# A change to a kernel

A Trainium2 kernel in Tile. Each change is traced through the code before it is run; then its result is given, and at the end why.

## The inputs

From the reference program:

~~~python
kernel_name = 'mk_adj_preln_d2_adj_512_dbc679'
def setup_inputs(seed: int = 0):
    np.random.seed(seed)
    _w = jnp.asarray
    def _rec_inputs():
        import jax
        import jax.numpy as jnp
        _gk = jax.random.key(seed)
        x = -0.0002928 + 1 * jax.random.normal(jax.random.fold_in(_gk, 1), (4096, 512), jnp.float32)
        _a = jax.random.bernoulli(jax.random.fold_in(_gk, 2), 0.0078125, (4096, 4096))
        _a = jnp.logical_or(_a, jnp.swapaxes(_a, -1, -2))
        _a = jnp.logical_or(_a, jnp.eye(4096, dtype=bool))
        _af = _a.astype(jnp.float32)
        _af = _af * jax.random.uniform(jax.random.fold_in(_gk, 3), (4096, 4096), jnp.float32, 0.05, 5.41998)
        adj = _af
        return x, adj
    x, adj = _rec_inputs()
    def _L0_gnn_setup():
        import jax, jax.numpy as jnp
        import numpy as np
        N = 8192
        D = 512
        key = jax.random.key(seed)
        ks = jax.random.split(key, 6)
        s = 1.0 / np.sqrt(D)
        return {'x': jax.random.normal(ks[0], (N, D), jnp.float32), 'spatial_encoding': jax.random.normal(ks[1], (N, N), jnp.float32), 'edge_encoding': jax.random.normal(ks[2], (N, N), jnp.float32), 'Wq': jax.random.normal(ks[3], (D, D), jnp.float32) * s, 'bq': jnp.zeros((D,), jnp.float32), 'Wk': jax.random.normal(ks[4], (D, D), jnp.float32) * s, 'bk': jnp.zeros((D,), jnp.float32), 'Wv': jax.random.normal(ks[5], (D, D), jnp.float32) * s, 'bv': jnp.zeros((D,), jnp.float32)}
    _L0_gnn_all = _L0_gnn_setup()
    _L0_gnn_in = {k: v for k, v in _L0_gnn_all.items() if k in ('Wq', 'bq', 'Wk', 'bk', 'Wv', 'bv', )}
    del _L0_gnn_all
    def _L1_gnn_setup():
        import jax, jax.numpy as jnp
        import numpy as np
        N, IN_DIM, OUT_DIM, NHEAD = (4096, 512, 64, 8)
        LK_ALPHA = 0.2
        EPS = 1e-06
        NEG_FILL = -32768.0
        key = jax.random.key(seed)
        kx, kw, ka1, ka2, kg = jax.random.split(key, 5)
        x = jax.random.normal(kx, (N, IN_DIM), dtype=jnp.float32)
        lim_w = 1.414 * np.sqrt(6.0 / (IN_DIM + OUT_DIM * NHEAD))
        W = jax.random.uniform(kw, (IN_DIM, OUT_DIM * NHEAD), minval=-lim_w, maxval=lim_w, dtype=jnp.float32)
        lim_a = 1.414 * np.sqrt(6.0 / (OUT_DIM + NHEAD))
        a1 = jax.random.uniform(ka1, (OUT_DIM, NHEAD), minval=-lim_a, maxval=lim_a, dtype=jnp.float32)
        a2 = jax.random.uniform(ka2, (OUT_DIM, NHEAD), minval=-lim_a, maxval=lim_a, dtype=jnp.float32)
        adj = (jax.random.uniform(kg, (N, N)) < 0.05).astype(jnp.float32)
        adj = jnp.maximum(adj, jnp.eye(N, dtype=jnp.float32))
        graph = adj
        mask = adj.astype(bool)
        a_ln = jnp.ones((OUT_DIM,), dtype=jnp.float32)
        b_ln = jnp.zeros((OUT_DIM,), dtype=jnp.float32)
        return {'x': x, 'graph': graph, 'mask': mask, 'W': W, 'a1': a1, 'a2': a2, 'a_ln': a_ln, 'b_ln': b_ln}
    _L1_gnn_all = _L1_gnn_setup()
    _L1_gnn_in = {k: v for k, v in _L1_gnn_all.items() if k in ('W', 'a1', 'a2', 'a_ln', 'b_ln', )}
    del _L1_gnn_all
    return {
        "x": x,
        "adj": adj,
        "L0_gnn_Wq": _L0_gnn_in["Wq"],
        "L0_gnn_bq": _L0_gnn_in["bq"],
        "L0_gnn_Wk": _L0_gnn_in["Wk"],
        "L0_gnn_bk": _L0_gnn_in["bk"],
        "L0_gnn_Wv": _L0_gnn_in["Wv"],
        "L0_gnn_bv": _L0_gnn_in["bv"],
        "L1_gnn_W": _L1_gnn_in["W"],
        "L1_gnn_a1": _L1_gnn_in["a1"],
        "L1_gnn_a2": _L1_gnn_in["a2"],
        "L1_gnn_a_ln": _L1_gnn_in["a_ln"],
        "L1_gnn_b_ln": _L1_gnn_in["b_ln"],
    }
~~~

## The kernel

This version passes the check below. Parts that the changes do not touch are left out, as marked.

~~~python
import math
from contextlib import ExitStack
import concourse.bass as bass
import concourse.tile as tile
from concourse import mybir
from concourse.bass import ts
from concourse.masks import make_identity
from concourse._compat import with_exitstack
F32 = mybir.dt.float32
BF16 = mybir.dt.bfloat16
AF = mybir.ActivationFunctionType
ALU = mybir.AluOpType
AX = mybir.AxisListType
PSUM = bass.MemoryType.PSUM
DRAM = bass.MemoryType.DRAM
P = 128
N = 4096
D = 512
NH = 8
HD = 64
NB = N // P
SB = 4
# ... lines 23 to 30 left out
GC = 512
NI = N // GC
HG = 4
# ... lines 34 to 87 left out
):
    nc = tc.nc
    seq = tc.keep_in_program_order
# ... lines 91 to 95 left out
    const = ctx.enter_context(tc.tile_pool(name="const", bufs=1))
# ... lines 97 to 99 left out
    ident_b = const.tile([P, P], BF16, name="ident_b")
# ... lines 101 to 104 left out
    HB = HD + 1
    back = const.tile([P, 2, HB], F32, name="back")
# ... lines 107 to 125 left out
        seq(nc.sync.dma_start(out=ap[ic, n // 2, :, :, n % 2], in_=rows[:, :, ts(n, P)]))
# ... lines 127 to 137 left out
    def means(pool, rows, name, mv=None, some=range(SB)):
# ... lines 139 to 197 left out
    prep = ctx.enter_context(tc.tile_pool(name="prep", bufs=1))
# ... lines 199 to 215 left out
    def weigh_weights():
        for k in range(KC):
            for e in range(2):
                for g in range(2):
# ... lines 220 to 227 left out
                    first = D // 2 + e * (NH // 2)
# ... lines 229 to 261 left out
    with tc.tile_pool(name="rows_in", bufs=2) as rows_in, tc.tile_pool(
        name="early", bufs=2
    ) as early, tc.tile_pool(name="kv", bufs=1) as kv:
        aa.extend(kv.tile([P, NH, HD], F32, name=f"a{e}_sb") for e in (1, 2))
        v = kv.tile([P, NB, D], F32, name="v")
        TILES = [(ic, jt) for ic in range(NI) for jt in range(NB)]
        n_tiles = len(TILES)
        raws, queries_of = {}, {}
        def load_blocks(t, rows):
            for q in range(SB):
                seq(nc.sync.dma_start(
                    out=t[q * R : (q + 1) * R],
                    in_=rows[:, ts(q, P)].rearrange("(m r) c -> r m c", r=R),
# ... lines 275 to 277 left out
        def load_adj0(s):
            ic, jt = TILES[s]
            ag = rows_in.tile([P, GC // R, P], F32, name="ag", tag="ag", bufs=2)
            load_blocks(ag, adj[ts(ic, GC), ts(jt // SB, GC)])
# ... lines 282 to 284 left out
        def load_chunk(ic, queue, factors=range(7)):
            loaded = queries_of.setdefault(ic, [])
            for f in factors:
                qt = early.tile([P, GC], F32, name="qt", tag="qt", bufs=11)
                seq(queue.dma_start(out=qt, in_=q_d[ic, :, f].rearrange("p k i -> p (k i)")))
                loaded.append(qt)
        H = GC // 2
# ... lines 292 to 315 left out
        with tc.tile_pool(name="proj_v", bufs=1) as pv, tc.tile_pool(
            name="proj_c", bufs=1
        ) as pc, tc.tile_pool(name="proj", bufs=2) as work, tc.tile_pool(name="proj_ps", bufs=2, space=PSUM) as psum:
# ... lines 319 to 332 left out
            def roots(sb):
                mv = mvs.pop(sb)
# ... lines 335 to 341 left out
            def scale(sb):
                rstd, shift = of_rows.pop(sb)
# ... lines 344 to 352 left out
            def hidden(sb, xt):
                h, sums = hidden_tiles(sb)
                for k in range(KC):
                    pt = psum.tile([P, 512], F32, name="pt", tag="pt", bufs=4)
                    for b in range(SB):
                        seq(nc.tensor.transpose(pt[:, ts(b, P)], xt[:, b, ts(k, P)], ident))
                    seq(nc.scalar.activation(
                        rows_of_sources(h[:, k, :]),
                        pt.rearrange("p (q c r) -> p q c r", c=SB, r=R), AF.Relu,
# ... lines 362 to 397 left out
            def seven(sides, weights, operands, out_of, add_bias, between):
                seen = set()
                banks = {}
                for stage_ in STAGES:
                    for u in range(2):
                        for bank, a, b, start, to in stage_:
                            if bank + str(u) not in banks or (bank == "Z" and start):
                                banks[bank + str(u)] = psum.tile(
# ... lines 406 to 408 left out
                            for k in range(2):
                                one, two = operands(sides[a], weights[b], k, u)
                                seq(nc.tensor.matmul(
                                    m, one, two, start=start and k == 0, stop=k == 1,
                                    skip_group_check=not start,
# ... lines 414 to 421 left out
                    if between:
                        between.pop(0)()
            def values_of(sb, between):
                def add_bias(o, m, to, u):
                    seq(nc.vector.tensor_add(o, m, bv_sb[:, ts(int(to[1]) - 1, H)]))
                seven(
                    hidden_sides(sb), wv, lambda a, b, k, u: (a[:, k, u, :], b[:, k, :]),
                    lambda to, u: v[:, sb * SB + 2 * u + int(to[0]) - 1, ts(int(to[1]) - 1, H)],
                    add_bias, between,
# ... lines 431 to 444 left out
            def queries(sb, between):
# ... lines 446 to 454 left out
                seven(
                    hidden_sides(sb), wa, lambda a, b, k, u: (b[:, k, ts(u, P)], a[:, k]),
                    out_of, add_bias, between,
# ... lines 458 to 482 left out
            def turn_weights(name, k, copy):
                pt = psum.tile([P, 512], F32, name="pw", tag="pt", bufs=4)
                for c in range(SB):
                    seq(nc.tensor.transpose(pt[:, ts(c, P)], raw[name][:, k, ts(c, P)], ident))
                seq(copy(turned[name][:, :, ts(k, P)], pt.rearrange("p (c i) -> p c i", c=SB)))
            def calls(f, *each):
                return [lambda a=a: f(*a) for a in each]
            ats = [early.tile([P, GC], F32, name="at", tag="qt", bufs=11) for _ in range(3)]
            for k in range(KC):
                turn_weights("k", k, nc.vector.tensor_copy if k % 2 else nc.scalar.copy)
            for k in range(2):
                turn_weights("q", k, nc.vector.tensor_copy if k % 2 else nc.scalar.copy)
            for k in range(KC):
                pa = psum.tile([P, 512], F32, name="pa", tag="XZ"[k % 2], bufs=2)
# ... lines 497 to 501 left out
                if k + 2 < KC:
                    turn_weights("q", k + 2, nc.scalar.copy)
                elif k + 1 < KC:
# ... lines 505 to 513 left out
            hidden(0, xts.pop(0))
# ... lines 515 to 536 left out
            for sb in range(NS):
# ... lines 538 to 554 left out
                if sb + 1 < NS:
                    hidden(sb + 1, xts.pop(sb + 1))
                if sb + 1 < NS:
                    queries(sb, ahead_of(sb + 2))
                else:
                    firsts = [t.rearrange("p h e -> p (h e)") for t in aa] + [bv_sb, ats[0]]
                    queries(sb, [
                        lambda s=s: turn_blocks(firsts[s], raws.pop(s), s) for s in range(SB)
                    ])
                    assert next(rest, None) is None and next(vectors, None) is None
        with tc.tile_pool(name="turns", bufs=6) as turns, tc.tile_pool(
            name="attn", bufs=2
        ) as work, tc.tile_pool(name="attn_ps", bufs=2, space=PSUM) as psum:
            later = {}
            turned, probs, sums, rows_of, totals = {}, {}, {}, {}, {}
            xz = psum.tile([P, 2, H], F32, name="XZ", tag="XZ", bufs=1)
# ... lines 571 to 578 left out
            def swap(s):
                turned[s] = turns.tile([P, GC], F32, name="aT", tag="aT", bufs=6)
                if s >= SB:
                    turn_blocks(turned[s], raws.pop(s), TILES[s][1] % SB)
            def for_layer_1(s):
                ic, jt = TILES[s]
# ... lines 585 to 589 left out
                nc.sync.dma_start(out=nT_d[jt, :, ts(ic, GC)], in_=ng)
                nc.sync.dma_start(out=gT_d[jt, :, ts(ic, GC)], in_=gs)
            def product(out, s, name_a, name_b, start):
                ic, jt = TILES[s]
                sides = zip(side_a(jt // SB, jt % SB // 2, name_a), side_b(ic, name_b))
                for k, (a, b) in enumerate(sides):
                    seq(nc.tensor.matmul(
                        out, a, b, start=start and k == 0, stop=k == 1,
                        skip_group_check=not start,
# ... lines 599 to 606 left out
            def exponent0(s):
                p = turned.pop(s)
                seq(nc.scalar.activation(p, p, AF.Exp, scale=2.0))
                probs[s] = p
            def pair_sums(s):
                ic, jt = TILES[s]
                (a11, a21), (a12, a22) = [
                    [p[:, ts(j, H)] for j in range(2)] for p in (probs.pop(s), probs.pop(s + 1))
# ... lines 615 to 623 left out
                if jt == 0:
# ... lines 625 to 632 left out
                one, two, t = v[:, jt, :], v[:, jt + 1, :], tv.pop(s)
# ... lines 634 to 637 left out
            def weighted(s, *which):
                ic, jt = TILES[s]
                for i, u in which:
                    if jt == 0 and u == 0:
                        sums.setdefault(ic, {})[i] = psum.tile(
# ... lines 643 to 645 left out
                    seq(nc.tensor.matmul(
                        sums[ic][i][:, u, :], a[:, ts(u, P)], b,
                        start=jt == 0 and u == 0, stop=jt == NB - 2,
                        skip_group_check=u == 1,
                    ))
            def stage(s, n, w):
# ... lines 652 to 658 left out
                elif n == 1:
# ... lines 660 to 663 left out
                elif n == 2:
# ... lines 665 to 673 left out
            def chunk_end(s, ic):
                rows = prep.tile([P, SB, D], F32, name="x1", tag="x1", bufs=1)
                c11, c12, c21, c22 = [
                    rows[:, 2 * j : 2 * j + 2, ts(f, H)] for j in range(2) for f in range(2)
                ]
                m = sums[ic]
                copy, add = nc.scalar.copy, nc.vector.tensor_add
# ... lines 681 to 684 left out
                def divide():
                    for b in range(SB):
                        seq(nc.scalar.activation(
                            rows[:, b, :], rows[:, b, :], AF.Identity,
                            scale=rows_of[ic][:, b : b + 1],
                        ))
                    seq(nc.gpsimd.dma_start(
                        out=rows, in_=x[ts(ic, GC), :].rearrange("(b p) d -> p b d", p=P),
                        accum_op=ALU.add,
                    ))
                def then(*pairs):
                    return lambda: [seq(f(*a)) for f, *a in pairs]
                ends.extend([
                    then((copy, c11, m[1]), (copy, c12, m[1])),
# ... lines 699 to 701 left out
                    then((add, c12, c12, m[3]), (copy, of_6, m[6])),
                    then((add, c12, c12, of_6), (add, c21, c21, of_6), (add, c22, c22, of_6)),
                ] if ic + 1 == NI else [
                    then((copy, c11, m[1])),
# ... lines 706 to 711 left out
                tasks = normalize_rows(ic, rows)
                if ic + 1 < NI:
                    for d, f, *a in [(1, divide)] + tasks:
                        later.setdefault(s + 2 * d, []).append(lambda f=f, a=a: f(*a))
                else:
                    last_tasks.extend(tasks)
                    rests.append(divide)
            def total_of_rows(ic):
                if ic + 1 < NI:
                    pt4 = psum.tile([P, 2, H], F32, name="pt4", tag="M6", bufs=1)[:, 0, 0:SB]
                else:
                    pt4 = xz[:, 0, 0:SB]
                total = totals.pop(ic)
# ... lines 725 to 736 left out
            def load_first():
# ... lines 738 to 740 left out
                firsts.append(t)
# ... lines 742 to 754 left out
            def bank_of(i):
                return psum.tile([P, 2, H], F32, name=f"of{i}", tag=f"M{i}", bufs=1)[:, 0]
# ... lines 757 to 766 left out
            for s in range(4):
                later.setdefault(2 * s, []).append(lambda s=s: for_layer_1(s))
            def end():
                if ends:
                    ends.pop(0)()
            for s in range(0, n_tiles, 2):
                ic, jt = TILES[s]
                more, ahead = 0 < s < n_tiles - 2, s + 4 < n_tiles
                last_pair = jt + 2 == NB
# ... lines 776 to 781 left out
                if jt == 16 and ic + 1 == NI:
                    load_first()
                if jt == 16 and ic + 1 < NI:
# ... lines 785 to 794 left out
                end()
# ... lines 796 to 802 left out
                end()
# ... lines 804 to 806 left out
                if jt == NB - 4 and ic + 1 < NI:
                    load_chunk(ic + 1, nc.sync, range(4, 7))
                if jt == 0 and ic:
# ... lines 810 to 812 left out
                if s + 2 == n_tiles:
                    end()
                weighted(s, (3, 0), (3, 1), (6, 0), (6, 1))
                if s + 2 == n_tiles:
                    end()
# ... lines 818 to 823 left out
                if last_pair:
                    end()
                    end()
                if more:
                    pair_sums(s + 2)
                for f in later.pop(s, []):
                    f()
    nX = []
    with tc.tile_pool(name="ga_g", bufs=2) as adjs, tc.tile_pool(
        name="ga_in", bufs=2
    ) as inputs, tc.tile_pool(name="gat", bufs=1) as gat, tc.tile_pool(
        name="ga", bufs=2
    ) as work, tc.tile_pool(name="ga_ps", bufs=2, space=PSUM) as psum:
        accs = psum.tile([P, 2, GC], F32, name="accs", tag="accs", bufs=1)
        JB = 4
        STEPS = [(ic, hg, jt) for ic in range(NI) for hg in range(NH // HG) for jt in range(NB)]
        n_steps = len(STEPS)
        inverses = gat.tile([P, NI, 2, 2, 2, 4], F32, name="inverses")
        loads, logits, groups = {}, {}, {}
        later = {}
# ... lines 844 to 846 left out
        def load_adj(q):
            ic, _, jt = STEPS[q * JB]
            z2 = inputs.tile([P, JB * P], BF16, name="z2", tag="z2", bufs=2)
            seq(nc.sync.dma_start(
                out=z2, in_=z2_d[:, STEPS[q * JB][1], jt * P : (jt + JB) * P]
            ))
            ng = inputs.tile([P, JB, GC], BF16, name="nb", tag="nb", bufs=2)
            seq(nc.sync.dma_start(
                out=ng, in_=nT_d[jt : jt + JB, :, ts(ic, GC)].rearrange("t p i -> p t i")
            ))
            nx = inputs.tile([P, JB, GC], BF16, name="nx", tag="nx", bufs=2)
            for r in range(2):
                seq(nc.sync.dma_start(
                    out=nx[ts(r, HD)],
                    in_=nT_d[jt : jt + JB, ts(1 - r, HD), ts(ic, GC)].rearrange("t p i -> p t i"),
                ))
            g = adjs.tile([P, JB, GC], F32, name="g", tag="g", bufs=2)
            seq(nc.sync.dma_start(
                out=g, in_=gT_d[jt : jt + JB, :, ts(ic, GC)].rearrange("t p i -> p t i")
            ))
            loads[q] = (g, (ng, nx), z2)
        def cols(ic, hg):
            rows = slice(ic * GC, (ic + 1) * GC)
            return rows, slice(hg * HG * HD, (hg + 1) * HG * HD)
        def open_group(n, queue):
            ic, hg, _ = STEPS[n]
            z1_left = z1_lefts[(2 * ic + hg) % 2]
            for first in (0, HD):
                rows = slice(first, first + 6)
                seq(queue.dma_start(out=z1_left[rows, :], in_=z1_d[rows, hg, ts(ic, GC)]))
            z1 = inputs.tile([P, GC], BF16, name="z1", tag="z1", bufs=2)
            seq(queue.dma_start(out=z1, in_=z1_d[:, hg, ts(ic, GC)]))
            u4 = inputs.tile([P, 2, GC], F32, name="u4", tag="u4", bufs=2)
            groups[ic, hg] = {"z1": z1, "z1_left": z1_left, "u4": u4}
            load_u4(n, 0, queue)
        def load_u4(n, e, queue):
            ic, hg, _ = STEPS[n]
            seq(queue.dma_start(
                out=groups[ic, hg]["u4"][:, e, :].rearrange("p (b i) -> p b i", i=P),
                in_=u4_d[ic * SB : (ic + 1) * SB, hg * HG + 1 + 2 * e, :]
                .unsqueeze(0).to_broadcast([P, SB, P]),
            ))
        def rows_out(ic, hg):
            r, c = cols(ic, hg)
            return out[r, c].rearrange("(b p) d -> p b d", p=P)
        lefts, rights = {}, {}
        def z_product(n, hh, out, start):
            ic, hg, jt = STEPS[n]
            rows = slice(32 * hh, 32 * hh + 6)
            seq(nc.tensor.matmul(
                out, loads[n // JB][2][rows, ts(jt % JB, P)], groups[ic, hg]["z1"][rows, :],
                start=bool(start), stop=False, skip_group_check=not start,
            ))
        def left_sums(n):
            lefts[n] = psum.tile([P, 2, GC], F32, name="l", tag="l", bufs=2)
            ic, hg, jt = STEPS[n]
            for r, c in ((0, 0), (1, 1), (0, 1), (1, 0)):
                seq(nc.tensor.matmul(
                    lefts[n][ts(c, HD), r, :], loads[n // JB][2][ts(r, HD), jt % JB * P + c * HD :][:, :HD],
                    groups[ic, hg]["z1_left"][ts(r, HD), :], start=True, stop=True,
                ))
        def left_relu(n):
            seq(nc.scalar.activation(lefts[n], lefts[n], AF.Relu, scale=4.0))
        def sums(n):
            jt = STEPS[n][2]
            left = lefts[n]
            right = [psum.tile([P, GC], F32, name=f"r{e}", tag=f"r{e}", bufs=1) for e in range(2)]
            out = [left[:, 0, :], right[0], left[:, 1, :], right[1]]
            for hh in (1, 3, 0, 2):
                z_product(n, hh, out[hh], hh % 2)
            masks = loads[n // JB][1]
            for first in (1, 0):
                for r, c in ((0, 0), (1, 1), (0, 1), (1, 0)):
                    rows = ts(r, HD)
                    seq(nc.tensor.matmul(
                        out[first + 2 * r][ts(c, HD), :], ident_b[rows, rows],
                        masks[r != c][rows, jt % JB, :], start=False, stop=True,
                        skip_group_check=first == 0,
                    ))
            rights[n] = right
        def both_heads(n):
            return loads[n // JB][0][:, STEPS[n][2] % JB, :].unsqueeze(1).to_broadcast([P, 2, GC])
        def right_leaky(n):
            ic, hg, jt = STEPS[n]
            t = work.tile([P, HG, GC], F32, name="t", tag="t", bufs=6)
# ... lines 932 to 937 stand in the diff
                ))
        def right_weigh(n):
            t = logits[n]
            seq(nc.gpsimd.tensor_mul(t[:, 2:4, :], t[:, 2:4, :], both_heads(n)))
        def left_weigh(n):
            seq(nc.vector.tensor_mul(logits[n][:, 0:2, :], lefts.pop(n), both_heads(n)))
# ... lines 944 to 957 stand in the diff
            ends = work.tile([P, 2], F32, name="ends", tag="ends", bufs=2)
            seq(nc.vector.tensor_reduce(ends[:, 0:1], some, AX.X, ALU.max))
            seq(nc.vector.tensor_reduce(ends[:, 1:2], some, AX.X, ALU.min))
            seq(nc.vector.tensor_scalar(
                good[:, first : first + 1], ends[:, 0:1], 1.0 / TINY, None, ALU.is_le
            ))
            seq(nc.vector.tensor_scalar(
                good[:, first + 1 : first + 2], ends[:, 1:2], 1.0 / HUGE1, None, ALU.is_ge
            ))
        of_all = inverses.rearrange("p i g f k q -> p (i g f k q)")
        of_last = of_all.shape[1] // (2 * NI)
        def check_early():
# ... lines 970 to 974 left out
            seq(nc.vector.tensor_scalar_mul(ends[:, 2:3], ends[:, 0:1], SPREAD))
            seq(nc.vector.tensor_tensor(good[:, 2:3], ends[:, 1:2], ends[:, 2:3], ALU.is_le))
            check_inverses(3, of_all[:, : of_all.shape[1] - of_last])
        def check_ranges():
            check_inverses(5, of_all[:, of_all.shape[1] - of_last :])
            pl = psum.tile([1, 7], F32, name="pl", tag="r0", bufs=1)
            seq(nc.tensor.matmul(pl, ones, good, start=True, stop=True))
            return pl
        def set_flag(pl):
            every = work.tile([1, 1], F32, name="every", tag="every", bufs=1)
            seq(nc.vector.tensor_reduce(every, pl, AX.X, ALU.add))
# ... lines 986 to 998 stand in the diff
                else:
                    pt = psum.tile([P, 1, GC], F32, name="pt1", tag="r1", bufs=1)
                for b in range(2 * ks[0], 2 * ks[-1] + 2):
                    col = (b % 2) * 2 * HB
                    for c in range(2):
                        seq(nc.tensor.matmul(
                            pt[ts(c, HD), b // 2 - ks[0], col : col + 2 * HB],
                            ob[hf][:, b * P + c * HD : b * P + (c + 1) * HD],
                            back.rearrange("p e c -> p (e c)"), start=True, stop=True,
                        ))
                grp["pt"] = pt[:, :, 0 : 4 * HB].rearrange("p k (b h c) -> p k b h c", h=2, c=HB)
            def divide(hf, ks=range(2)):
                v = grp.pop("pt")
                for k in ks:
                    of = v[:, k - ks[0]]
                    rinv = inverses[:, ic, hg, hf, k].rearrange("p (b h) -> p b h", h=2)
                    seq(nc.vector.reciprocal(rinv, of[:, :, :, HD]))
                    seq(nc.vector.tensor_mul(
                        y[:, 2 * k : 2 * k + 2, hf], of[:, :, :, 0:HD],
                        rinv.unsqueeze(3).to_broadcast([P, 2, 2, HD]),
                    ))
            def flat(t):
                return t.rearrange("p b f h e -> p (b f h e)")
            def add(t, what):
                if what is own_d:
                    ap = own_d[ic, :, :, hg].rearrange("p b f d -> p b (f d)")
                    to = t.rearrange("p b f h e -> p b (f h e)")
                else:
                    ap, to = x1_d[ic, hg].rearrange("p b f d -> p (b f d)"), flat(t)
# ... lines 1028 to 1030 left out
            def negative():
                seq(nc.gpsimd.tensor_scalar(flat(grp["e"]), flat(y), -1.0, LOWEST, ALU.min, ALU.max))
# ... lines 1033 to 1036 left out
            def close():
                seq(nc.sync.dma_start(
                    out=rows_out(ic, hg), in_=grp["e"].rearrange("p b f h e -> p b (f h e)")
                ))
            if n > n_steps:
# ... lines 1042 to 1046 left out
                def half(t, hf):
                    return t[:, :, hf].rearrange("p b h e -> p b (h e)")
                room()
                e = grp["e"]
                for hf, queue in enumerate((nc.scalar, nc.sync)):
                    (nc.scalar.copy, nc.vector.tensor_copy)[hf](ob[hf], accs[:, hf, :])
                    to_rows(hf)
                    divide(hf)
                    if hf:
                        pl = check_ranges()
                    seq(nc.vector.tensor_add(half(y, hf), half(y, hf), of_rows[0][:, :, hf]))
                    seq(nc.vector.tensor_scalar_min(half(e, hf), half(y, hf), -1.0))
                    exp_of(half(e, hf))
                    if hf:
                        set_flag(pl)
                    seq(nc.vector.scalar_tensor_tensor(
                        half(y, hf), half(y, hf), -1.0, of_rows[1][:, :, hf], ALU.max, ALU.add
                    ))
                    seq(nc.vector.tensor_add(half(e, hf), half(e, hf), half(y, hf)))
                    seq(queue.dma_start(out=rows_out(ic, hg)[:, :, ts(hf, P)], in_=half(e, hf)))
# ... lines 1067 to 1081 stand in the diff
        left = {}
        def at_step(d, f, *a):
            left.setdefault(d, []).append(lambda: f(*a))
        xns, owns, states, ys, deviating = {}, {}, {}, {}, {}
        h1s = work.tile([P, 2, GC], F32, name="h1s", tag="e", bufs=1)
        sqs = work.tile([P, 2, NH, HD], F32, name="sqs", tag="y", bufs=1)
        def chunk_tile(name):
            return work.tile([P, HG, GC], F32, name=name, tag="t", bufs=6)
        def load_normalized(ic):
            if ic < 2:
                xns[ic] = adjs.tile([P, JB, GC], F32, name="xns", tag="g", bufs=2)
            else:
# ... lines 1094 to 1099 left out
        def turn(r):
            m = one_bank("r0")
# ... lines 1102 to 1104 left out
        def project(r):
            if r % 3 == 1:
                ys[r] = accs
            else:
                ys[r] = psum.tile([P, 2, GC], F32, name="y", tag="l", bufs=2)
            for n in range(2 * KC):
# ... lines 1111 to 1115 left out
                for f in at_blocks.pop((r, n), []):
# ... lines 1117 to 1129 left out
        def deviation(r):
            v, root = deviating[r]
            q = prep.tile([P, NH], F32, name="nq", tag="nq", bufs=1)
            w = prep.tile([P, NH], F32, name="nw", tag="nw", bufs=1)
            seq(nc.vector.tensor_mul(q, root, v))
            seq(nc.vector.scalar_tensor_tensor(w, q, -0.5, root, ALU.mult, ALU.mult))
            seq(nc.vector.scalar_tensor_tensor(w, w, 1.5, q, ALU.add, ALU.mult))
            seq(nc.vector.tensor_scalar_add(w, w, STD_EPS))
            seq(nc.vector.reciprocal(v, w))
        def standardize(r):
            ic, b = r // SB, r % SB
            v, _ = deviating.pop(r)
            if b == 0:
                nX.append(gat.tile([P, SB, NH, HD], F32, name=f"nX{ic}"))
                owns[ic] = chunk_tile("own")
                states[ic] = prep.tile([P, SB, 2, NH], F32, name="at", tag="at", bufs=2)
            f, o = nX[ic][:, b].rearrange("p h e -> p (h e)"), owns[ic][:, b, :]
            y = ys.pop(r)
# ... lines 1148 to 1161 left out
        def split(ic, engine=nc.vector):
            at = states.pop(ic)
            chunk = slice(ic * SB, (ic + 1) * SB)
# ... lines 1165 to 1170 left out
            def by_groups(t):
                return t.rearrange("p b (g h) -> p b g h", h=HG)
            def piece(e, i):
                kind, first = ((2, 3), (0, 0))[e]
                return parts[:, :, kind : kind + 2, :, first + i]
# ... lines 1176 to 1199 left out
        def one_bank(tag):
            return psum.tile([P, GC], F32, name="m", tag=tag, bufs=1)
        def sides(ic, b, tag="r1"):
            m = one_bank(tag)
            r = ic * SB + b
            for kind in range(4):
                seq(nc.tensor.matmul(
                    m[:, ts(kind, P)], parts[:, b, kind].rearrange("p h r -> p (h r)"),
                    ident_b, start=True, stop=True,
                ))
            zc = prep.tile([P, 4, P], BF16, name="zc", tag="zc", bufs=4)
            seq(nc.scalar.copy(zc.rearrange("p k c -> p (k c)"), m))
# ... lines 1212 to 1217 left out
        def fours(ic, tag="r1"):
# ... lines 1219 to 1221 left out
            seq(nc.scalar.copy(u4c, m))
            rows = slice(ic * SB, (ic + 1) * SB)
            seq(nc.sync.dma_start(
                out=u4_d[rows].rearrange("q h (c r) -> q (h c) r", r=R).rearrange("q x r -> x q r"),
# ... lines 1226 to 1233 left out
        def at_block(r, f, *a):
            at_blocks.setdefault(r, []).append(lambda: f(*a))
# ... lines 1236 to 1238 left out
        for ic in range(NI):
            k = SB * ic
            for q in range(SB):
                at_block(k + 5 + q // 2, store_own, ic, q)
            at_block(k + 6, ones_in, ic)
            if ic >= 2:
                at_block(k - 7, load_normalized, ic)
            if ic + 1 == NI:
                break
            places = (k + 6, k + 7, (k + 8, 3), k + 8) if ic + 2 < NI else (
                k + 6, (k + 7, 2), (k + 7, 5), k + 7)
            for b in range(SB):
                at_block(places[b], sides, ic, b)
# ... lines 1252 to 1258 stand in the diff
            at_block(2 + d, f, *a)
        at_block(0, rests[0])
        at_block(12, first_group)
        at_block(14, load_adj, 0)
        for ic in range(2):
            load_normalized(ic)
        for r in range(-1, NB):
            if r + 1 < NB:
                if r >= 0:
                    turn(r + 1)
            if r >= 0:
                project(r)
                variance(r)
            if r >= 1:
                deviation(r - 1)
                standardize(r - 1)
            for f in at_blocks.pop(r, []):
                f()
# ... lines 1277 to 1283 stand in the diff
                f()
        def split_last():
            pieces = split(NI - 1, nc.gpsimd)
            for n in range(2, 10):
                later.setdefault((n, "end"), []).append(lambda: some_of(pieces, 2))
        later[1, "end"] = [split_last]
        for b in range(SB):
            later.setdefault((10 + 2 * b, "mid"), []).append(lambda b=b: sides(NI - 1, b))
        later[18, "mid"] = [lambda: fours(NI - 1)]
        left_sums(0)
        left_relu(0)
        def extra(n, place):
            for f in later.pop((n, place), []):
                f()
        last_in = []
        for n in range(n_steps + 4):
            q = n // JB + 1
            if n == n_steps:
                check_early()
                last_in.append(work.tile([P, HG, GC], F32, name="t", tag="t", bufs=6))
                for k, ap in enumerate((own_d[NI - 1, :, :, 1], x1_d[NI - 1, 1])):
                    seq(nc.sync.dma_start(
                        out=last_in[0][:, 2 * k : 2 * k + 2, :].rearrange("p f c -> p (f c)")
                        .rearrange("p (b d) -> p b d", b=SB),
                        in_=ap.rearrange("p b f d -> p b (f d)"),
                    ))
            if n % JB == 0 and q < n_steps // JB:
                load_adj(q)
            if n + 10 < n_steps and STEPS[n + 10][2] == 0:
                open_group(n + 10, nc.sync)
            if n + 6 < n_steps and STEPS[n + 6][2] == 0:
                load_u4(n + 6, 1, nc.sync)
            if n < n_steps:
                sums(n)
            for f in left.pop(n, []):
                f()
            if n + 1 < n_steps:
                left_sums(n + 1)
            if n < n_steps:
                right_leaky(n)
                right_weigh(n)
            if n + 1 < n_steps:
# ... lines 1326 to 1332 stand in the diff
            if done:
                if n < n_steps + 1:
                    values(n - 4, 1)
                if n % JB == 3:
                    loads.pop((n - 4) // JB)
            if n == n_steps + 3:
                for m, hf in ((n - 6, 0), (n - 5, 0), (n - 6, 1), (n - 5, 1)):
                    values(m, hf)
# ... lines 1341 to 1349 stand in the diff
@with_exitstack
def general_path(
    ctx: ExitStack,
    tc: tile.TileContext,
    x: bass.AP,
    adj: bass.AP,
    wqT: bass.AP,
    bq: bass.AP,
    wkT: bass.AP,
    bk: bass.AP,
    wvT: bass.AP,
    bv: bass.AP,
# ... lines 1362 to 1367 left out
):
    nc = tc.nc
    const = ctx.enter_context(tc.tile_pool(name="const", bufs=1))
# ... lines 1371 to 1373 left out
    q_d = dram.tile([NB, P, KC, P], F32, name="q_d")
    x1_d = dram.tile([N, D], F32, name="x1_d")
    def relu_layernorm_T(src, sb, work, psum):
# ... lines 1377 to 1393 left out
        for k in range(KC):
            pt = psum.tile([P, 512], F32, name="pt", tag="pt", bufs=2)
            for c in range(SB):
                nc.tensor.transpose(pt[:, ts(c, P)], xt[:, c, ts(k, P)], ident)
            nc.scalar.activation(hT[:, k, :], pt, AF.Relu)
        return hT
    with tc.tile_pool(name="kv", bufs=1) as kv:
        kT = kv.tile([P, KC, N], F32, name="kT")
        v = kv.tile([P, NB, D], F32, name="v")
        with tc.tile_pool(name="proj_c", bufs=1) as pc, tc.tile_pool(
            name="proj", bufs=2
        ) as work, tc.tile_pool(name="proj_ps", bufs=2, space=PSUM) as psum:
# ... lines 1406 to 1416 left out
            for sb in range(NS):
                hT = relu_layernorm_T(x, sb, work, psum)
                qs = work.tile([P, KC, SB * P], F32, name="qs", tag="qs", bufs=2)
                for o in range(KC):
                    pq = psum.tile([P, 512], F32, name="pq", tag="mm", bufs=4)
# ... lines 1422 to 1430 left out
                for o in range(KC):
                    pk = psum.tile([P, 512], F32, name="pk", tag="mm", bufs=4)
# ... lines 1433 to 1439 left out
                for c in range(SB):
                    pv = psum.tile([P, 512], F32, name="pv", tag="mm", bufs=4)
# ... lines 1442 to 1446 left out
        with tc.tile_pool(name="attn", bufs=2) as work, tc.tile_pool(
            name="attn_ps", bufs=2, space=PSUM
        ) as psum:
# ... lines 1450 to 1457 left out
            def scores(s, qt):
                m8 = work.tile([P, NC], F32, name="m8", tag="m8", bufs=2)
                for c in range(NC):
                    ps = psum.tile([P, 512], F32, name="ps", tag="ps", bufs=3)
# ... lines 1462 to 1472 left out
            def weighted_values(i, s, xi, total):
                rinv = work.tile([P, 1], F32, name="rinv", tag="rinv", bufs=2)
                nc.vector.reciprocal(rinv, total)
                acc = psum.tile([P, D], F32, name="acc", tag="acc", bufs=2)
                def av(g, pT):
                    for t in range(4):
                        j = 4 * g + t
                        nc.tensor.matmul(
                            acc, pT[:, ts(t, P)], v[:, j, :], start=j == 0, stop=j == NB - 1
                        )
                last = None
                for g in range(NC):
                    pt = psum.tile([P, 512], F32, name="pt", tag="pt", bufs=3)
                    for t in range(4):
                        nc.tensor.transpose(pt[:, ts(t, P)], s[:, ts(4 * g + t, P)], ident)
                    pT = work.tile([P, 512], F32, name="pT", tag="pT", bufs=3)
                    if g % 2:
                        nc.scalar.copy(pT, pt)
                    else:
                        nc.vector.tensor_copy(pT, pt)
# ... lines 1493 to 1501 left out
            for i in range(NB):
                s, _, xi = tiles.pop(i)
                total = work.tile([P, 1], F32, name="total", tag="total", bufs=2)
                nc.scalar.activation(s, s, AF.Exp, bias=negm, accum_out=total)
                if i + 1 < NB:
                    negm = scores(*tiles[i + 1][:2])
                if i + 2 < NB:
                    tiles[i + 2] = load(i + 2)
                weighted_values(i, s, xi, total)
    gat = ctx.enter_context(tc.tile_pool(name="gat", bufs=1))
    nX = gat.tile([P, NB, D], F32, name="nX")
    at1 = gat.tile([P, NB, NH], F32, name="at1")
    at1s = gat.tile([P, NB, NH], F32, name="at1s")
    rows = gat.tile([3 * NH, N], BF16, name="rows")
    sel = gat.tile([3 * NH, NH, P], BF16, name="sel")
    with tc.tile_pool(name="gat_c", bufs=1) as pc, tc.tile_pool(name="gat_w", bufs=2) as work, tc.tile_pool(
        name="gat_ps", bufs=2, space=PSUM
    ) as psum:
# ... lines 1520 to 1527 left out
        ident_b = pc.tile([P, P], BF16, name="ident_b")
        nc.vector.tensor_copy(ident_b, ident)
# ... lines 1530 to 1539 left out
        for sb in range(NS):
            hT = relu_layernorm_T(x1_d, sb, work, psum)
            pr = psum.tile([3 * NH, SB * P], F32, name="pr", tag="pr", bufs=2)
            for c in range(SB):
                b = sb * SB + c
                px = psum.tile([P, D], F32, name="px", tag="px", bufs=3)
# ... lines 1546 to 1559 left out
                y = nX[:, b, :]
# ... lines 1561 to 1574 left out
                nc.tensor.matmul(
                    pr[:, ts(c, P)], parts.rearrange("p s h -> p (s h)"), ident_b, start=True, stop=True
                )
            nc.scalar.copy(rows[:, ts(sb, SB * P)], pr)
        nc.vector.tensor_scalar_mul(at1s, at1, SLOPE)
    with tc.tile_pool(name="ga", bufs=2) as work, tc.tile_pool(name="ga_ps", bufs=2, space=PSUM) as psum:
        ITEMS = [(i, h) for i in range(NB) for h in range(NH)]
        blocks, logits, negms = {}, {}, {}
# ... lines 1583 to 1592 left out
        def leaky(n, c):
            i, h = ITEMS[n]
            if c == 0:
                logits[n] = work.tile([P, N], F32, name="t", tag="t", bufs=3)
            t = logits[n][:, ts(c, 1024)]
            pb = psum.tile([P, 1024], F32, name="pb", tag="pb", bufs=2)
            for e in range(2):
                nc.tensor.matmul(
                    pb[:, ts(e, 512)], sel[:, h, :], rows[:, ts(2 * c + e, 512)], start=True, stop=True
# ... lines 1602 to 1604 left out
        def weigh(n):
            i, _ = ITEMS[n]
            t = logits[n]
# ... lines 1608 to 1615 left out
        def finish(i):
            b = blocks.pop(i)
# ... lines 1618 to 1632 left out
        for n, (i, h) in enumerate(ITEMS):
            if h == 0:
                blocks[i]["y"] = work.tile([P, D], F32, name="y", tag="y", bufs=2)
                blocks[i]["acc"] = psum.tile([P, D], F32, name="acc1", tag="acc1", bufs=2)
            if h == 2 and i >= 1 and i + 1 < NB:
                load_block(i + 1)
            if h == NH - 2 and i + 1 < NB:
                fill(i + 1)
            t = logits.pop(n)
            total = work.tile([P, 1], F32, name="total1", tag="total1", bufs=2)
            nc.scalar.activation(t, t, AF.Exp, bias=negms.pop(n), accum_out=total)
# ... lines 1644 to 1646 left out
            def av(g, pT):
                for k in range(4):
                    j = 4 * g + k
                    nc.tensor.matmul(
                        acc, pT[:, ts(k, P)], nX[:, j, ts(h, HD)], start=j == 0, stop=j == NB - 1
                    )
            last = None
            for g in range(NC):
                pt = psum.tile([P, 512], F32, name="pt1", tag="pt1", bufs=2)
                for k in range(4):
                    nc.tensor.transpose(pt[:, ts(k, P)], t[:, ts(4 * g + k, P)], ident)
                pT = work.tile([P, 512], F32, name="pT1", tag="pT1", bufs=3)
                nc.scalar.copy(pT, pt)
# ... lines 1660 to 1667 left out
            nc.vector.scalar_tensor_tensor(
                blocks[i]["y"][:, ts(h, HD)], acc, rinv, nX[:, i, ts(h, HD)], ALU.mult, ALU.add
# ... lines 1670 to 1672 left out
_SHAPE = (N, D)
def kernel(**inputs):
# ... lines 1675 to 1695 left out
    for name, v in laid.items():
        v = np.ascontiguousarray(v)
        arrays[f"in_{name}_dram"] = v
        args.append(
            nc.dram_tensor(f"in_{name}_dram", v.shape, mybir.dt.from_np(v.dtype), kind="ExternalInput").ap()
        )
    args.append(nc.dram_tensor("out_dram", _SHAPE, F32, kind="ExternalOutput").ap())
# ... lines 1703 to 1706 left out
~~~

## The check

Each version is built for the chip and then run in the instruction-level simulator with its race detector on. The run must end, and the outputs must be finite and agree with the reference within bounds. A version can fail by a data race, a semaphore race, a deadlock, NaN or inf, wrong values, a read of memory that it has not written, or a refusal by the build. The simulator fills memory that was never written with NaN and refuses most reads of bytes that still belong to an earlier tile. Tile gives a tile its slot at its first write; tiles of one tag take their slots in the order in which the code first writes them, while other ready work may be reordered; a deadlock over slots is found when the kernel is built.

## Change 1, to the kernel above

~~~diff
--- before.py
+++ after.py
@@ -932,6 +932,8 @@
             logits[n] = t
             right, u4 = rights.pop(n), groups[ic, hg]["u4"]
             for e in (1, 0):
+                if e == 0:
+                    extra(n, "between")
                 h = hg * HG + 1 + 2 * e
                 seq(nc.vector.scalar_tensor_tensor(
                     t[:, 2 + e, :], u4[:, e, :], at2m[:, jt, h : h + 1], right[e], ALU.max, ALU.add
@@ -944,14 +946,15 @@
         def exponent(n, heads=slice(0, HG)):
             t = logits[n][:, heads, :]
             seq(nc.scalar.activation(t, t, AF.Exp))
-        def values(n, hf):
+        def values(n, hf, cols=slice(0, GC)):
             ic, hg, jt = STEPS[n]
-            grp = groups[ic, hg]
             t = logits.pop(n) if hf else logits[n]
+            first = cols.start == 0
             for e in range(2):
                 seq(nc.tensor.matmul(
-                    accs[ts(e, HD), hf, :], nX[jt // SB][:, jt % SB, hg * HG + 2 * hf + e, :],
-                    t[:, hf + 2 * e, :], start=jt == 0, stop=jt == NB - 1,
+                    accs[ts(e, HD), hf, cols], nX[jt // SB][:, jt % SB, hg * HG + 2 * hf + e, :],
+                    t[:, hf + 2 * e, cols], start=jt == 0 and first, stop=jt == NB - 1,
+                    skip_group_check=not first,
                 ))
         good = work.tile([P, 7], F32, name="good", tag="good", bufs=1)
         def check_inverses(first, some):
@@ -986,13 +989,13 @@
             seq(nc.vector.tensor_scalar(flag, every, 7.0 * P - 0.5, None, ALU.is_lt))
         def finish(n, ic, hg):
             grp = groups.pop((ic, hg))
-            ob = [work.tile([P, GC], F32, name=f"ob{k}", tag=f"ob{k}", bufs=1) for k in range(2)]
+            obs = work.tile([P, 2, GC], F32, name="ob", tag="ob", bufs=1)
+            ob = [obs[:, k, :] for k in range(2)]
             y = work.tile([P, SB, 2, 2, HD], F32, name="y", tag="y", bufs=1)
             def room():
                 grp["e"] = work.tile([P, SB, 2, 2, HD], F32, name="e", tag="e", bufs=1)
             def copies():
-                seq(nc.scalar.copy(ob[0], accs[:, 0, :]))
-                seq(nc.vector.tensor_copy(ob[1], accs[:, 1, :]))
+                seq(nc.scalar.copy(obs, accs))
             def to_rows(hf, ks=range(2)):
                 if len(ks) == 2:
                     pt = psum.tile([P, 2, GC], F32, name="pt1", tag="l", bufs=2)
@@ -1067,15 +1070,18 @@
                 return
             for hf in range(2):
                 for k in range(2):
-                    later.setdefault((n + 1 + 2 * hf + k, "mid"), []).append(
-                        lambda hf=hf, k=k: (to_rows(hf, range(k, k + 1)), divide(hf, range(k, k + 1)))
+                    later[n + 2 + 2 * hf + k, "rows"] = [
+                        lambda hf=hf, k=k: to_rows(hf, range(k, k + 1))
+                    ]
+                    later.setdefault((n + 2 + 2 * hf + k, "mid"), []).append(
+                        lambda hf=hf, k=k: divide(hf, range(k, k + 1))
                     )
             for d, f in (
                 (5, lambda: add(y, own_d)), (8, room), (8, negative), (9, positive),
                 (10, lambda: exp_of(flat(grp["e"]))), (12, lambda: onto(grp["e"], y)),
                 (15, lambda: add(grp["e"], x1_d)), (21, close),
             ):
-                later.setdefault((n + d, "end"), []).append(f)
+                later.setdefault((n + 1 + d, "end"), []).append(f)
             copies()
         def ones_in(k):
             seq(nc.vector.memset(nX[k][:, :, :, HF:HD], 1.0))
@@ -1252,7 +1258,7 @@
             if ic + 2 < NI:
                 at_block((k + 7, 3), fours, ic)
             else:
-                at_block(k + 7, fours, ic, "r0")
+                at_block((k + 7, 0), fours, ic, "r0")
         for ic in range(NI - 1):
             at_block(SB * ic + 4, split_all, ic)
         for d, f, *a in last_tasks:
@@ -1277,7 +1283,7 @@
         for r in sorted(at_blocks):
             for f in at_blocks.pop(r):
                 at_step(r - NB + 2, f)
-        at_step(0, deviation, NB - 1)
+        later[0, "between"] = [lambda: deviation(NB - 1)]
         later[0, "mid"] = [lambda: standardize(NB - 1)]
         def some_of(pieces, count):
             for _, f in zip(range(count), pieces):
@@ -1326,7 +1332,12 @@
                 left_relu(n + 1)
             done, ready = 0 <= n - 4 < n_steps, 0 <= n - 2 < n_steps
             if done and n < n_steps + 1:
-                values(n - 4, 0)
+                if (n, "rows") in later:
+                    values(n - 4, 0, slice(0, GC // 2))
+                    extra(n, "rows")
+                    values(n - 4, 0, slice(GC // 2, GC))
+                else:
+                    values(n - 4, 0)
             extra(n, "mid")
             if n < n_steps:
                 left_weigh(n)
@@ -1341,9 +1352,11 @@
                 for hf in range(2):
                     values(n - 4, hf)
             if done and STEPS[n - 4][2] == NB - 1:
+                if ready:
+                    exponent(n - 2, slice(0, 1))
                 finish(n, *STEPS[n - 4][:2])
                 if ready:
-                    exponent(n - 2)
+                    exponent(n - 2, slice(1, HG))
             elif ready:
                 exponent(n - 2)
             extra(n, "end")
~~~

### Trace

1. The diff, hunk by hunk.
- `right_leaky`: runs `extra(n, "between")` before the `e == 0` VectorE instruction.
- `values`: gains `cols`; `start=jt == 0 and first`, `skip_group_check=not first`; PSUM `accs`. The name `grp` goes.
- `finish`: tags `ob0` and `ob1` become one tile `obs` [P, 2, GC], tag `ob`; one ScalarE copy of both banks of `accs`.
- Deferred work: `to_rows` moves to key `(n+2+2hf+k, "rows")`, `divide` to the same step at "mid"; the "end" tasks move one step later. Tags `r1`, `y`, `e`.
- `fours` for ic = 6 moves from key `k + 7` to `(k + 7, 0)`, PSUM tag `r0`.
- `deviation(NB - 1)` moves from `left[0]` to `later[0, "between"]`.
- Main loop: on "rows" steps `values(n-4, 0)` is split into column halves around `to_rows`.
- Group end: `exponent(n-2)` is split into head 0 before `finish` and heads 1 to 3 after it.

2. `extra` in `right_leaky`. It is defined before the main loop, where `right_leaky` is first called, so the name resolves. Only `(0, "between")` is set. The step order is `sums`, `left`, `left_sums`, `right_leaky`, ..., `extra(n, "mid")`, so `deviation(31)` still precedes `standardize(31)`, which pops `deviating[31]`. `variance(31)` ran in the block loop. The neighbours on VectorE read `u4` and `right[e]`; `deviation` touches `nq`, `nw`, `v` and `root` only. Whether a task in `left[2]` or later needs `v` does not matter, since those come after step 0.

3. Which `jt` meets the split? `finish` fires when `STEPS[n-4][2] == 31`: n = 35, 67, ..., 515 (`n_steps` = 8·2·32 = 512). For n = 35 the "rows" keys are 37, 38, 39, 40, so `values` runs on STEPS 33 to 36, which have jt = 1, 2, 3, 4. For n = 483 the keys are 485 to 488, again jt 1 to 4. For n = 515, `n > n_steps` returns before any key is set. The jt = 0 step is n = 36, which has no "rows" key and runs unsplit with `start=True` over all 512 columns.

4. Accumulation bits. `accs[:, hf, :]` is 512 fp32, one bank per `hf`. At jt = 0, e = 0 writes partitions 0 to 63 and e = 1 writes 64 to 127, both with start. The Trainium skill, "PSUM — Partial Sum Buffer", states that the start flag clears the bits of the whole bank on the quadrants written, and that later writes add where the bit is set. All 512 columns are set after jt = 0. The halves 0:256 and 256:512 at jt 1 to 4 carry start False and add. Does the interleaved `to_rows` clear them? It writes `pt1` on tag `r1` with `start=True`, a different tile in a different bank, so the bits of `accs` stay. `first` is `cols.start == 0`, True for the default slice, so unsplit calls keep their old flags. The first half is a partial write inside an open group with the check left on; the group check is not among the printed lines, and the hardware rule is met. With hf = 0, `logits[n]` is read without a pop, so both halves find it, and `values(n-4, 1)` pops it later.

5. Tag `r1` has one slot. At step 37 the writes run as follows: `sums(37)` writes `right[1]`; `right_leaky(37)` reads it at e = 1; `to_rows(0, [0])` allocates `pt1` and writes it; `divide` at "mid" reads it on VectorE; `sums(38)` writes the next `r1`. Can the slot wait form a cycle? `pt1` waits on `right_leaky(37)`, which is earlier in VectorE order and depends on `sums(37)`, earlier in TensorE order. The second half of `values` queues behind `to_rows` and nothing earlier waits on it. `sums(38)` waits on `divide`, whose inputs are already issued. The other `r1` users in the main loop are `sides(7, b)` at "mid" of steps 10, 12, 14, 16 and `fours` at 18, none within 37 to 40. No cycle forms.

6. `grp["pt"]`. It is set at "rows" and popped at "mid" of the same step, one pair per step, with the same `ks`. The plain assignment `later[..., "rows"] = [...]` overwrites nothing, as the keys of successive groups lie 32 apart. The condition `done and n < n_steps + 1` holds for every key up to 488, so every "rows" list is run.

7. The copy. `nc.scalar.copy(obs, accs)` reads 1024 fp32 across two banks, 4 KiB per partition. `left_relu` already applies one ScalarE instruction to a [P, 2, GC] PSUM tile, and "Advanced Engine Details and Errata" in the Trainium skill states that trn2 can read several banks in one instruction. It reads `accs` after `values(31, 1)` in the same step. `values(32, 0)` at step 36 overwrites `accs`, and Tile orders that write behind the read. SBUF use is unchanged: 2 × 2048 bytes before, 4096 bytes now. The last reader of `obs` is at step 40 and the next write is at step 67. In the last-group path `ob[hf]` are views of `obs`, written by ScalarE and VectorE on disjoint columns before `to_rows(hf)` reads them.

8. The "end" tasks. `y` is first written by `divide` at steps 37 to 40. `add(y, own_d)` now sits at 35+1+5 = 41, after the fourth `divide` at 40. Then `room` and `negative` run at 44, `positive` at 45, exp at 46, `onto` at 48, the second add at 51 and `close` at 57. The next `finish` at 67 finds `y` and `e` free. For n = 483, `close` runs at 505, inside the loop's range of 516 and before the final `room()` at 515.

9. The exponent split. At n = 35, `exponent(33, slice(0, 1))` and `exponent(33, slice(1, 4))` cover the four heads once each. `logits[33]` was weighed at step 33 and is read by `values` at step 37. At n = 515, n-2 = 513 is not ready, so neither call runs. ScalarE order is exp, copy, exp; the copy waits on TensorE `values(31, 1)`, which needs `exponent(31)` from step 33, already issued.

10. `fours(6, "r0")`. With k = 24 the key is `(31, 0)`. `project(31)` pops `(r, n)` for n in 0 to 7, so the key is consumed and no tuple reaches `sorted(at_blocks)`. It previously ran at the end of block 31, after `sides(6, 3)`. It now runs before `sides(6, 1)` at (31, 2). Does it depend on `sides`? For ic < 6 the passing code places `fours` at (k+7, 3), before three of the four `sides`, so it needs only the split. `split_all(6)` runs at block 28, as `split_all(ic)` runs three blocks ahead for the others. The body of `fours` is left out (lines 1219 to 1221). On tag `r0`, `turn(31)` was issued in iteration r = 30 and iteration 31 has no `turn`. The evacuation of `turn(31)`'s bank lies in left-out lines 1102 to 1104, inside `turn`, so it precedes `project(31)`. The next `r0` user is `sums(0)`, which waits on the ScalarE copy into `u4c`.

11. Weighing. No printed line gives a race, an unwritten read, a slot cycle or a wrong sum. The riskiest new access is the half-width accumulation into `accs[:, 0]` around `to_rows`. It is closed by the keys starting at `n + 2`, which leave jt = 0 unsplit, and by `pt1` living on tag `r1`. The residual risk lies in the left-out bodies of `turn` and `fours` and in the group check. The forecast is a pass.

Verdict before the run: it passes the check (chance of passing: 85 in 100).

### Result

The version passed the check.

## Why change 1 passed

A near version failed with a data race:

~~~text
PsumBankConflict: PSUM bank conflict (core 0): PE WRITE(accs_11403) and the earlier PE WRITE(accs_11403) both use PSUM bank 1, partitions 0-31, and nothing orders them: the earlier instruction is PE instruction #5017 and engine PE is only synchronized with PE instructions through #4991. PSUM collision: two Tensor Engine matmuls from different row tiles (stationary operands at SBUF partitions 64 and 0, tiling mode 64x64) write the same PSUM bank quadrant (partitions 0-63 and 0-63) without ordering. The PE array runs different row tiles of one tiling mode concurrently; on trn2 this is NRT error 1004 (PSUM_COLLISION) at 4 or more fp32 columns per matmul and silently wrong sums at 1-2 columns.
[cut]
~~~

From that version to this one (the hunks that bear on the fault; 8 others are left out):

~~~diff
--- before.py
+++ after.py
@@ -948,26 +947,14 @@
             t = logits[n][:, heads, :]
             seq(nc.scalar.activation(t, t, AF.Exp))
-        def values(n, hf):
+        def values(n, hf, cols=slice(0, GC)):
             ic, hg, jt = STEPS[n]
             t = logits.pop(n) if hf else logits[n]
+            first = cols.start == 0
             for e in range(2):
                 seq(nc.tensor.matmul(
-                    accs[ts(e, HD), hf, :], nX[jt // SB][:, jt % SB, hg * HG + 2 * hf + e, :],
-                    t[:, hf + 2 * e, :], start=jt == 0, stop=jt == NB - 1,
+                    accs[ts(e, HD), hf, cols], nX[jt // SB][:, jt % SB, hg * HG + 2 * hf + e, :],
+                    t[:, hf + 2 * e, cols], start=jt == 0 and first, stop=jt == NB - 1,
+                    skip_group_check=not first,
                 ))
-        def half_values(n, k, cols=slice(0, GC)):
-            ic, hg, jt = STEPS[n]
-            t = logits[n]
-            for e in range(2):
-                for r in range(2):
-                    rows, hf = ts(r, HD), (r + k) % 2
-                    seq(nc.tensor.matmul(
-                        accs[ts(e, HD), hf, cols],
-                        nX[jt // SB][rows, jt % SB, hg * HG + 2 * hf + e, :],
-                        t[rows, hf + 2 * e, cols],
-                        start=jt == 0 and k == 0, stop=jt == NB - 1 and k == 1,
-                    ))
-            if k:
-                logits.pop(n)
         good = work.tile([P, 7], F32, name="good", tag="good", bufs=1)
         def check_inverses(first, some):
@@ -1349,9 +1324,4 @@
             for f in left.pop(n, []):
                 f()
-            done, ready = 0 <= n - 4 < n_steps, 0 <= n - 2 < n_steps
-            halves = done and n < n_steps
-            cut = halves and STEPS[n - 4][2] > 0
-            if cut:
-                half_values(n - 4, 0, slice(0, GC // 2))
             if n + 1 < n_steps:
                 left_sums(n + 1)
@@ -1361,19 +1331,17 @@
             if n + 1 < n_steps:
                 left_relu(n + 1)
-            if halves:
-                half_values(n - 4, 0, slice(GC // 2 if cut else 0, GC))
-            elif done and n < n_steps + 1:
-                values(n - 4, 0)
-            extra(n, "rows", 0)
-            if n < n_steps:
-                masks(n, 0)
-            extra(n, "rows", 1)
+            done, ready = 0 <= n - 4 < n_steps, 0 <= n - 2 < n_steps
+            if done and n < n_steps + 1:
+                if (n, "rows") in later:
+                    values(n - 4, 0, slice(0, GC // 2))
+                    extra(n, "rows")
+                    values(n - 4, 0, slice(GC // 2, GC))
+                else:
+                    values(n - 4, 0)
             extra(n, "mid")
             if n < n_steps:
                 left_weigh(n)
             if done:
-                if halves:
-                    half_values(n - 4, 1)
-                elif n < n_steps + 1:
+                if n < n_steps + 1:
                     values(n - 4, 1)
                 if n % JB == 3:
~~~

The change holds because every matmul of `values` into `accs` keeps whole 128-partition operands. `values` splits only the columns: `accs[ts(e, HD), hf, cols]` from `nX[jt // SB][:, jt % SB, ...]` and `t[:, hf + 2 * e, cols]`. With `[:, ...]` no two row tiles meet in a bank.

The near version's `half_values` cut the contraction instead: `rows, hf = ts(r, HD), (r + k) % 2`. Bank `hf = 1`, partitions 0-63, is written from SBUF partition 64 at k = 0 and from partition 0 at k = 1. Bank `hf = 0` gets the same two row tiles in the other order. That matches the message: `accs`, operands "at SBUF partitions 64 and 0", 64x64 tiling. It gives only PSUM bank 1, #5017 and #4991, so it does not name the step or the `hf`; the diff removes all of these row-tile writes.

The rule stands in the message and in the Trainium skill, "PSUM — Partial Sum Buffer": different row tiles of one tiling mode may not write one bank quadrant together, and software must order them.

The column split is also safe for accumulation. The "rows" keys start at `n + 2`, so the halves fall on jt = 1 to 4. Step jt = 0 runs whole with `start=True` and sets the bits of all 512 columns; `pt1` on tag `r1` clears another bank. The chip was not run.

The trace in hindsight. The forecast was right. Steps 3 and 4 decided it: keys 37 to 40 give jt 1 to 4, jt = 0 stays unsplit, and `pt1` lies in another bank. 

Step 4 did not ask whether the halves come from different row tiles, the hazard that the near version met; the full-partition operands close it.

Step 10 rested on the left-out bodies of `fours` and `turn`, step 2 on those of `variance` and `standardize`, and step 4 left the group check open. The run settles these for the build and the simulator: the first half with the check on was accepted, and `fours` at `(31, 0)` raised nothing.

To carry over. When accumulating matmuls into one PSUM tile are split or interleaved, check which axis is cut. A column split of an accumulation may carry the start flag only on the first matmul issued in each bank quadrant, since it clears the bits of the whole bank there; a split of the operands' partitions makes row tiles, which, in one tiling mode, must not write the same bank quadrant unordered.
